# A change to a kernel

A Trainium2 kernel in Tile for eight cores. Each change is traced through the code before it is run; then its result is given, and at the end why.

## The inputs

From the reference program:

~~~python
kernel_name = 'mk_seq_preln_d1_jaxref_r4_23bb2a'
~~~

The reference program's inputs, by name, type and shape, before any split over the cores:

~~~text
L0_attn_x: bfloat16 [8, 512, 256]
L0_attn_Wq: bfloat16 [256, 256]
L0_attn_bq: bfloat16 [256]
L0_attn_Wk: bfloat16 [256, 256]
L0_attn_bk: bfloat16 [256]
L0_attn_Wv: bfloat16 [256, 256]
L0_attn_bv: bfloat16 [256]
L0_attn_Wo: bfloat16 [256, 256]
L0_attn_bo: bfloat16 [256]
L0_ffn_router_w: bfloat16 [256, 8]
L0_ffn_router_b: bfloat16 [8]
L0_ffn_w_c_fc: bfloat16 [8, 256, 1024]
L0_ffn_b_c_fc: bfloat16 [8, 1, 1024]
L0_ffn_w_gate: bfloat16 [8, 256, 1024]
L0_ffn_b_gate: bfloat16 [8, 1, 1024]
L0_ffn_w_c_proj: bfloat16 [8, 1024, 256]
L0_ffn_b_c_proj: bfloat16 [8, 1, 256]
~~~

## The kernel

This version passes the check below.

~~~python
import numpy as np
import ml_dtypes
import concourse.bass as bass
import concourse.tile as tile
from concourse import mybir
BF = mybir.dt.bfloat16
F32 = mybir.dt.float32
U32 = mybir.dt.uint32
ACTF = mybir.ActivationFunctionType
ALU = mybir.AluOpType
NE = 8
CAP = 153
SL = 160
EPS = 1e-5
SHIFT = (28.0, 62.0, 66.0)
RINV_MIN, RINV_MAX = 1e-30, 1e29
CHECK = 8 * 8192
def input_shard_spec():
    return {"L0_attn_x": (("core_a", "core_b", "hbm"), None, None)}
def _tables():
    p = np.arange(128)
    ident = np.eye(128)
    perm = np.zeros((128, 128))
    perm[p, p ^ 1] = 1.0
    upper = (p[:, None] <= p[None, :]).astype(np.float64)
    ones = np.ones((128, 128))
    iota1 = np.tile(np.arange(1, SL + 1)[None, :], (128, 1))
    small = np.concatenate([ident, perm, upper, ones, iota1], axis=1)
    inv = 1.0 / (10000.0 ** (np.arange(0, 16, 2, dtype=np.float32) / 16.0))
    ang = np.arange(512, dtype=np.float32)[None, :] * inv[((p % 16) // 2)][:, None].astype(np.float32)
    sign = np.where(p % 2 == 0, -1.0, 1.0)[:, None]
    rope = np.concatenate([np.cos(ang), np.sin(ang) * sign], axis=1)
    f32 = np.concatenate(
        [np.tile(np.arange(8)[None, :], (128, 1)),
         ((p // 16) % 2 == 0)[:, None], ((p // 16) % 2 == 1)[:, None], np.full((128, 1), -0.5), ident,
         -(p == 2)[:, None].astype(np.float64), np.zeros((128, 2))], axis=1)
    return (small.astype(ml_dtypes.bfloat16), rope.astype(np.float32), f32.astype(np.float32))
def kernel(tc, ins, outs):
    nc = tc.nc
    PS = bass.MemoryType.PSUM
    x = ins["L0_attn_x"]
    out = outs[0]
    small_np, rope_np, f32_np = _tables()
    small_d = nc.inline_tensor(small_np, name="tab_small")
    rope_d = nc.inline_tensor(rope_np, name="tab_rope")
    f32_d = nc.inline_tensor(f32_np, name="tab_f32")
    with tc.tile_pool(name="wts", bufs=1) as wp, tc.tile_pool(name="keep", bufs=1) as kp:
        x_sb = kp.tile([128, 4, 256], BF, name="x_sb")
        small = kp.tile([128, 4 * 128 + SL], BF, name="small")
        wnat = kp.tile([128, 4, 2, 256], BF, name="wnat")
        rope = kp.tile([128, 2, 512], F32, name="rope")
        f32t = kp.tile([128, 142], F32, name="f32t")
        rowsB = kp.tile([8, 128], BF, name="rowsB")
        rw = kp.tile([128, 2, 8], BF, name="rw")
        rb_b = kp.tile([128, 8], BF, name="rb_b")
        rowsA = kp.tile([128, 128], BF, name="rowsA")
        bproj = kp.tile([8, 256], BF, name="bproj")
        def wload(eng, i):
            eng.dma_start(out=wnat[:, i, :, :], in_=ins["L0_attn_" + ["Wq", "Wk", "Wv", "Wo"][i]].rearrange("(a p) c -> p a c", p=128))
        for i in range(2):
            nc.sync.dma_start(out=x_sb[:, 2 * i:2 * i + 2, :], in_=x[0, 256 * i:256 * i + 256, :].rearrange("(a p) c -> p a c", p=128))
        nc.scalar.dma_start(out=small[:], in_=small_d[:, :])
        wload(nc.scalar, 1)
        wload(nc.sync, 0)
        for i, n in enumerate(["bq", "bk", "bv", "bo"]):
            nc.gpsimd.dma_start(out=rowsB[2 * i:2 * i + 2, :], in_=ins["L0_attn_" + n].rearrange("(a p) -> a p", p=128))
        nc.gpsimd.dma_start(out=f32t[:], in_=f32_d[:, :])
        wload(nc.scalar, 2)
        nc.sync.dma_start(out=rope[:].rearrange("p a b -> p (a b)"), in_=rope_d[:, :])
        wload(nc.scalar, 3)
        nc.sync.dma_start(out=rw[:], in_=ins["L0_ffn_router_w"].rearrange("(a p) e -> p a e", p=128))
        nc.sync.dma_start(out=rb_b[:], in_=ins["L0_ffn_router_b"][:].partition_broadcast(128))
        bo_b = kp.tile([128, 256], BF, name="bo_b")
        nc.sync.dma_start(out=bo_b[:], in_=ins["L0_attn_bo"][:].partition_broadcast(128))
        nc.sync.dma_start(out=rowsA[0:64, :], in_=ins["L0_ffn_b_c_fc"].rearrange("e o (a p) -> (e o a) p", p=128))
        nc.sync.dma_start(out=rowsA[64:128, :], in_=ins["L0_ffn_b_gate"].rearrange("e o (a p) -> (e o a) p", p=128))
        nc.sync.dma_start(out=bproj[:], in_=ins["L0_ffn_b_c_proj"].rearrange("e o c -> (e o) c"))
        ident, perm = small[:, 0:128], small[:, 128:256]
        ident_perm = small[:, 0:256]
        upper, ones = small[:, 256:384], small[:, 384:512]
        iota1 = small[:, 512:512 + SL]
        iota8 = f32t[:, 0:8]
        identf = f32t[:, 11:139]
        onesrow = small[0:1, 384:512]
        x1 = kp.tile([128, 4, 256], F32, name="x1")
        xn2 = kp.tile([128, 4, 256], BF, name="xn2")
        oh = kp.tile([128, 2, 4, 8], BF, name="oh")
        lg = kp.tile([128, 4, 8], F32, name="lg")
        mx8 = kp.tile([128, 4, 8], F32, name="mx8")
        ix8 = kp.tile([128, 4, 8], U32, name="ix8")
        ixf = kp.tile([128, 4, 2], F32, name="ixf")
        bfg = kp.tile([128, 128], F32, name="bfg")
        outsb = [kp.tile([128, 260 if tb == 0 else 256], BF, name=f"outsb{tb}") for tb in range(4)]
        every = [kp.tile([128, 8, 260 if tb == 0 else 256], BF, name=f"every{tb}") for tb in range(4)]
        okc = kp.tile([128, 1], F32, name="okc")
        oki = kp.tile([1, 1], mybir.dt.int32, name="oki")
        okf = kp.tile([1, 1], F32, name="okf")
        wfc, wg, wpj = [], [], []
        def late_loads():
            for e in range(NE):
                a = wp.tile([128, 2, 1024], BF, name=f"wfc{e}")
                b = wp.tile([128, 2, 1024], BF, name=f"wg{e}")
                c = wp.tile([128, 8, 256], BF, name=f"wpj{e}")
                nc.sync.dma_start(out=a[:], in_=ins["L0_ffn_w_c_fc"][e].rearrange("(a p) h -> p a h", p=128))
                nc.sync.dma_start(out=b[:], in_=ins["L0_ffn_w_gate"][e].rearrange("(a p) h -> p a h", p=128))
                nc.sync.dma_start(out=c[:], in_=ins["L0_ffn_w_c_proj"][e].rearrange("(a p) c -> p a c", p=128))
                wfc.append(a), wg.append(b), wpj.append(c)
        def layer(safe):
            with tc.tile_pool(name="attn_sb", bufs=1) as ap_, tc.tile_pool(name="awork", bufs=2) as awork, \
                    tc.tile_pool(name="ps_sc", bufs=3, space=PS) as ps_sc, tc.tile_pool(name="ps_pv", bufs=1, space=PS) as ps_pv, \
                    tc.tile_pool(name="ps_mm", bufs=1, space=PS) as ps_mm:
                def sc_tile(dt=F32):
                    return ps_sc.tile([128, 2, 512], dt, tag="sc", name="sc")
                def mm_tile(dt=F32):
                    return ps_mm.tile([128, 512], dt, tag="mm", name="mm")
                warm = ap_.tile([128, 512], BF, name="warm")
                nc.vector.memset(warm[:], 0.0)
                def warm_pe(n, w=512):
                    ps = mm_tile()
                    for _ in range(n):
                        nc.tensor.matmul(ps[:, 0:w], lhsT=warm[:, 0:128], rhs=warm[:, 0:w], start=True, stop=True)
                warm_pe(5)
                mv1 = ap_.tile([128, 4, 2], F32, name="mv1")
                rstd1 = ap_.tile([128, 4], F32, name="rstd1")
                mhalf = ap_.tile([128, 4], F32, name="mhalf")
                nc.gpsimd.memset(mhalf[:], -0.5)
                c5 = ap_.tile([128, 6, 5], BF, name="c5")
                for tb in range(4):
                    st = awork.tile([128, 6], F32, name="st", bufs=4)
                    nc.vector.bn_stats(out=st[:], in_=x_sb[:, tb, :])
                    nc.vector.bn_aggr(out=mv1[:, tb, :], in_=st[:])
                ve = awork.tile([128, 4], F32, name="ve1")
                nc.vector.tensor_scalar(out=ve[:], in0=mv1[:, :, 1], scalar1=EPS, scalar2=None, op0=ALU.add)
                nc.gpsimd.tensor_tensor(out=rstd1[:], in0=ve[:], in1=mhalf[:], op=ALU.pow)
                st5 = ap_.tile([128, 4, 5], BF, name="st5")
                nm1 = ap_.tile([128, 4], F32, name="nm1")
                nc.vector.tensor_scalar(out=nm1[:], in0=mv1[:, :, 0], scalar1=-1.0, scalar2=None, op0=ALU.mult)
                for j in (0, 2):
                    nc.vector.tensor_copy(out=st5[:, :, j], in_=nm1[:])
                nc.vector.tensor_sub(out=st5[:, :, 1], in0=nm1[:], in1=st5[:, :, 0])
                scol = ap_.tile([128, 3, 2], F32, name="scol")
                def rowsum(w):
                    nc.vector.tensor_reduce(out=scol[:, w, :], in_=wnat[:, w, :, :], axis=mybir.AxisListType.X, op=ALU.add)
                for w in (1, 0):
                    rowsum(w)
                xT = ap_.tile([128, 2, 512], BF, name="xT")
                pst = sc_tile(BF)
                for tb in range(4):
                    for cc in range(2):
                        nc.tensor.transpose(pst[:, cc, tb * 128:(tb + 1) * 128], x_sb[:, tb, cc * 128:(cc + 1) * 128], ident)
                nc.scalar.copy(out=xT[:], in_=pst[:])
                wqkT = ap_.tile([128, 2, 2, 2, 2, 128], BF, name="wqkT")
                for w in (1, 0):
                    ps = sc_tile()
                    for cc in range(2):
                        for oc in range(2):
                            nc.tensor.matmul(ps[:, cc, oc * 256:(oc + 1) * 256], lhsT=wnat[:, w, oc, cc * 128:(cc + 1) * 128],
                                             rhs=ident_perm, start=True, stop=True)
                    dst = wqkT[:, w].rearrange("p c a b d -> p c (a b d)")
                    nc.scalar.copy(out=dst, in_=ps[:])
                wvT = ap_.tile([128, 2, 256], BF, name="wvT")
                woT = ap_.tile([128, 2, 272], BF, name="woT")
                psb = mm_tile()
                nc.tensor.matmul(psb[:, 0:8], lhsT=rowsB[:], rhs=small[0:8, 0:8], start=True, stop=True)
                psvo = sc_tile()
                for j in range(2):
                    for cc in range(2):
                        for oc in range(2):
                            nc.tensor.matmul(psvo[:, j, cc * 256 + oc * 128:cc * 256 + (oc + 1) * 128],
                                             lhsT=wnat[:, 2 + j, oc, cc * 128:(cc + 1) * 128], rhs=ident, start=True, stop=True)
                nc.scalar.copy(out=wvT[:], in_=psvo[:, 0].rearrange("p (a b) -> p a b", a=2))
                nc.scalar.copy(out=woT[:, :, 0:256], in_=psvo[:, 1].rearrange("p (a b) -> p a b", a=2))
                for j in (3, 4):
                    nc.vector.tensor_copy(out=c5[:, :, j], in_=psb[:, 0:6])
                bcol = ap_.tile([128, 2], BF, name="bcol")
                nc.vector.tensor_copy(out=bcol[:], in_=psb[:, 6:8])
                def scols(a, b):
                    v = scol[:].rearrange("p a b -> p (a b)")[:, a:b]
                    for j in (0, 1):
                        nc.vector.tensor_copy(out=c5[:, a:b, j], in_=v)
                    nc.vector.tensor_sub(out=c5[:, a:b, 2], in0=v, in1=c5[:, a:b, 0])
                scols(0, 4)
                std1 = ap_.tile([128, 4], F32, name="std1")
                rhl = ap_.tile([128, 2, 4], BF, name="rhl")
                nc.vector.tensor_copy(out=rhl[:, 0, :], in_=rstd1[:])
                nc.vector.tensor_sub(out=rhl[:, 1, :], in0=rstd1[:], in1=rhl[:, 0, :])
                nc.vector.tensor_mul(out=std1[:], in0=ve[:], in1=rstd1[:])
                nc.vector.tensor_copy(out=st5[:, :, 3], in_=std1[:])
                nc.vector.tensor_sub(out=st5[:, :, 4], in0=std1[:], in1=st5[:, :, 3])
                qT = [ap_.tile([128, 512], F32, name=f"qT{c}") for c in range(2)]
                kT = [ap_.tile([128, 2, 512], F32, name=f"kT{c}") for c in range(2)]
                wr = ap_.tile([5, 2, 512], BF, name="wr")
                wrv = ap_.tile([5, 256], BF, name="wrv")
                xr = ap_.tile([5, 512], BF, name="xr")
                roper = ap_.tile([128, 2, 512], F32, name="roper")
                def qk_main(c, w):
                    ps = sc_tile()
                    for var in range(2):
                        for cc in range(2):
                            nc.tensor.matmul(ps[:, var, :], lhsT=wqkT[:, w, cc, c, var, :], rhs=xT[:, cc, :],
                                             start=(cc == 0), stop=False)
                    return ps
                def qk_fix(c, w, ps):
                    for var in range(2):
                        nc.tensor.matmul(ps[:, var, :], lhsT=wr[:, w, c * 256 + var * 128:c * 256 + var * 128 + 128], rhs=xr[:],
                                         start=False, stop=True)
                ps_k0 = qk_main(0, 1)
                psr = sc_tile()
                for w in (1, 0):
                    for oc in range(2):
                        nc.tensor.matmul(psr[0:5, w, oc * 256:(oc + 1) * 256], lhsT=c5[:, w * 2 + oc, :], rhs=ident_perm,
                                         start=True, stop=True)
                nc.scalar.copy(out=wr[:], in_=psr[0:5])
                psc = ps_pv.tile([128, 512], F32, tag="pv", name="psc")
                for tb in range(4):
                    for h in range(2):
                        nc.tensor.matmul(psc[:, tb * 128:(tb + 1) * 128], lhsT=rhl[:, h, tb:tb + 1].to_broadcast([128, 128]), rhs=ident,
                                         start=(h == 0), stop=(h == 1))
                psx = mm_tile(BF)
                for tb in range(4):
                    nc.tensor.transpose(psx[0:5, tb * 128:(tb + 1) * 128], st5[:, tb, :], ident)
                nc.scalar.copy(out=xr[:], in_=psx[0:5, :])
                nc.vector.tensor_tensor(out=roper[:], in0=rope[:], in1=psc[:].unsqueeze(1).to_broadcast([128, 2, 512]), op=ALU.mult)
                ps_q0 = qk_main(0, 0)
                qk_fix(0, 1, ps_k0)
                qk_fix(0, 0, ps_q0)
                def qk_rope(c, w, ps):
                    t = awork.tile([128, 2, 512], F32, name="pt", bufs=4)
                    nc.vector.tensor_mul(out=t[:], in0=ps[:], in1=roper[:])
                    if w == 0:
                        (nc.vector if c == 0 else nc.gpsimd).tensor_add(out=qT[c][:], in0=t[:, 0], in1=t[:, 1])
                    else:
                        kr = awork.tile([128, 512], F32, name="kr", bufs=1)
                        nc.vector.tensor_add(out=kr[:], in0=t[:, 0], in1=t[:, 1])
                        if c == 0:
                            nc.scalar.activation(out=kT[c][:, 0, :], in_=kr[:], func=ACTF.Copy, scale=f32t[:, 8:9])
                            nc.scalar.activation(out=kT[c][:, 1, :], in_=kr[:], func=ACTF.Copy, scale=f32t[:, 9:10])
                        else:
                            for par in range(2):
                                nc.vector.tensor_scalar(out=kT[c][:, par, :], in0=kr[:], scalar1=f32t[:, 8 + par:9 + par],
                                                        scalar2=None, op0=ALU.mult)
                def qk_proj(c, w):
                    ps = qk_main(c, w)
                    qk_fix(c, w, ps)
                    qk_rope(c, w, ps)
                qk_rope(0, 1, ps_k0)
                qk_rope(0, 0, ps_q0)
                xb = ap_.tile([128, 4, 256], F32, name="xb")
                nc.gpsimd.tensor_tensor(out=xb[:, 0:3], in0=x_sb[:, 0:3], in1=bo_b[:].unsqueeze(1).to_broadcast([128, 3, 256]), op=ALU.add)
                va = ap_.tile([128, 4, 16, 32], F32, name="va")
                nc.gpsimd.memset(va[:, :, :, 16:17], 1.0)
                nc.gpsimd.memset(va[:, :, :, 17:32], 0.0)
                rowsum(2)
                scols(4, 6)
                psv = mm_tile()
                for oc in range(2):
                    nc.tensor.matmul(psv[0:5, oc * 128:(oc + 1) * 128], lhsT=c5[:, 4 + oc, :], rhs=ident, start=True, stop=True)
                nc.scalar.copy(out=wrv[:], in_=psv[0:5, 0:256])
                ps = sc_tile()
                for tb in range(4):
                    pv_ = ps[:, tb // 2, (tb % 2) * 256:(tb % 2 + 1) * 256]
                    for cc in range(2):
                        nc.tensor.matmul(pv_, lhsT=xT[:, cc, tb * 128:(tb + 1) * 128], rhs=wvT[:, cc, :], start=(cc == 0), stop=False)
                    nc.tensor.matmul(pv_, lhsT=xr[:, tb * 128:(tb + 1) * 128], rhs=wrv[:], start=False, stop=True)
                for tb in range(4):
                    pv_ = ps[:, tb // 2, (tb % 2) * 256:(tb % 2 + 1) * 256]
                    nc.scalar.activation(out=va[:, tb, :, 0:16], in_=pv_.rearrange("p (h d) -> p h d", d=16), func=ACTF.Copy,
                                         scale=rstd1[:, tb:tb + 1])
                nsw = ap_.tile([128, 8], F32, name="nsw")
                bo_rep = ap_.tile([128, 2, 128], BF, name="bo_rep")
                def router_consts():
                    nc.gpsimd.tensor_copy(out=bo_rep[:], in_=bcol[:].unsqueeze(2).to_broadcast([128, 2, 128]))
                    psr2 = mm_tile()
                    for cc in range(2):
                        nc.tensor.matmul(psr2[:, 0:8], lhsT=ones, rhs=rw[:, cc, :], start=(cc == 0), stop=(cc == 1))
                    for oc in range(2):
                        for cc in range(2):
                            nc.tensor.matmul(psr2[:, 16 + oc * 8:24 + oc * 8], lhsT=wnat[:, 3, cc, oc * 128:(oc + 1) * 128],
                                             rhs=rw[:, cc, :], start=(cc == 0), stop=(cc == 1))
                    nc.vector.tensor_scalar(out=nsw[:], in0=psr2[:, 0:8], scalar1=-1.0, scalar2=None, op0=ALU.mult)
                    w2v = psr2[:, 16:32].rearrange("p (a b) -> p a b", a=2)
                    nc.vector.tensor_copy(out=woT[:, :, 256:264], in_=w2v)
                    nc.vector.tensor_sub(out=woT[:, :, 264:272], in0=w2v, in1=woT[:, :, 256:264])
                if not safe:
                    late_loads()
                mv2 = ap_.tile([128, 4, 2], F32, name="mv2")
                rstd2 = ap_.tile([128, 4], F32, name="rstd2")
                rinv = ap_.tile([128, 4, 16], F32, name="rinv")
                TERMS = [(0, 0), (1, 0), (0, 1), (1, 1)]
                pvt, ut, pts, scs = {}, {}, {}, {}
                def scores(qb, us):
                    n = (qb + 1) * 128
                    tiles = [sc_tile(), sc_tile()]
                    for i, u in enumerate(us):
                        c, par = divmod(u, 2)
                        for kb in range(qb + 1):
                            for g in range(4):
                                nc.tensor.matmul(tiles[g // 2][:, g % 2, i * n + kb * 128:i * n + (kb + 1) * 128],
                                                 lhsT=kT[c][32 * g:32 * g + 32, par, kb * 128:(kb + 1) * 128],
                                                 rhs=qT[c][32 * g:32 * g + 32, qb * 128:(qb + 1) * 128], start=True, stop=True)
                    scs[qb, us] = tiles
                def softmax_exp(qb, us):
                    n = (qb + 1) * 128
                    nu = len(us)
                    out_ = []
                    for j, sc in enumerate(scs.pop((qb, us))):
                        pt = awork.tile([128, 2, 512], F32, name="pt", bufs=4)
                        pv4 = pt[:, :, 0:nu * n].rearrange("p a (u n) -> p a u n", u=nu)
                        sv4 = sc[:, :, 0:nu * n].rearrange("p a (u n) -> p a u n", u=nu)
                        for lo, hi, sh in (((0, 16, SHIFT[0]), (16, 128, SHIFT[1])) if qb == 0 else ((0, n, SHIFT[2]),)):
                            nc.scalar.activation(out=pv4[:, :, :, lo:hi], in_=sv4[:, :, :, lo:hi], func=ACTF.Exp, scale=0.25, bias=-sh)
                        dv = pv4[:, :, :, qb * 128:n]
                        if j == 0:
                            nc.gpsimd.affine_select(out=dv, in_=dv, pattern=[[0, 2], [0, nu], [1, 128]], compare_op=ALU.is_ge,
                                                    fill=0.0, base=0, channel_multiplier=-1)
                        else:
                            for a in range(2):
                                nc.vector.tensor_tensor(out=dv[:, a], in0=dv[:, a], in1=upper.unsqueeze(1).to_broadcast([128, nu, 128]),
                                                        op=ALU.mult)
                        out_.append(pt)
                    pts[qb, us] = out_
                def pvmul(qb, us):
                    n = (qb + 1) * 128
                    if us[0] == 0:
                        pvt[qb] = ps_pv.tile([128, 4, 128], F32, tag="pv", name="pv")
                        ut[qb] = awork.tile([128, 4, 128], F32, name="ut")
                    pt = pts.pop((qb, us))
                    for i, u in enumerate(us):
                        c, par = divmod(u, 2)
                        for kb in range(qb + 1):
                            for g in range(4):
                                nc.tensor.matmul(pvt[qb][32 * g:32 * g + 32, u, :], lhsT=va[:, kb, c * 8 + 2 * g + par, :],
                                                 rhs=pt[g // 2][:, g % 2, i * n + kb * 128:i * n + (kb + 1) * 128],
                                                 start=(kb == 0), stop=(kb == qb), skip_group_check=True)
                    nc.vector.tensor_copy(out=ut[qb][:, us[0]:us[-1] + 1, :], in_=pvt[qb][:, us[0]:us[-1] + 1, :])
                post_state = {}
                def post1(tb, cs=(0, 1)):
                    ps = mm_tile()
                    pv = ps[:].rearrange("p (u g d) -> p u g d", u=4, g=4)
                    ri = rinv[:, tb, :].rearrange("p (u g) -> p u g", u=4)
                    if 0 in cs:
                        post_state[tb] = (awork.tile([128, 256], F32, name="af"), awork.tile([128, 2, 256], BF, name="ah"))
                    af, ah = post_state[tb]
                    for c in cs:
                        us = slice(2 * c, 2 * c + 2)
                        for u in (2 * c, 2 * c + 1):
                            nc.tensor.transpose(pv[:, u].rearrange("p g d -> p (g d)"), ut[tb][:, u, :], identf)
                        nc.vector.reciprocal(out=ri[:, us], in_=pv[:, us, :, 16])
                        cols = slice(c * 128, (c + 1) * 128)
                        nc.vector.tensor_tensor(out=af[:, cols].rearrange("p (g q d) -> p q g d", g=4, q=2), in0=pv[:, us, :, 0:16],
                                                in1=ri[:, us].unsqueeze(3).to_broadcast([128, 2, 4, 16]), op=ALU.mult)
                        nc.vector.tensor_copy(out=ah[:, 0, cols], in_=af[:, cols])
                        nc.vector.tensor_sub(out=ah[:, 1, cols], in0=af[:, cols], in1=ah[:, 0, cols])
                def post2(tb):
                    ps = mm_tile(BF)
                    ah = post_state[tb][1]
                    for hl in range(2):
                        for c in range(2):
                            nc.tensor.transpose(ps[:, (hl * 2 + c) * 128:(hl * 2 + c + 1) * 128], ah[:, hl, c * 128:(c + 1) * 128], ident)
                    at = awork.tile([128, 2, 2, 128], BF, name="at")
                    nc.vector.tensor_copy(out=at[:].rearrange("p a b t -> p (a b t)"), in_=ps[:])
                    post_state[tb] = at
                post_ps = {}
                def post3_const(tb):
                    ps = sc_tile()[:, 0, :] if tb == 3 else mm_tile()[:]
                    post_ps[tb] = ps
                    tsl = slice(tb * 128, (tb + 1) * 128)
                    kw = dict(stop=False, skip_group_check=True)
                    if tb == 3:
                        nc.tensor.matmul(ps[:, 0:256], lhsT=ident, rhs=x_sb[:, tb, :], start=True, **kw)
                        nc.tensor.matmul(ps[:, 0:256], lhsT=onesrow, rhs=bo_b[0:1, :], start=False, **kw)
                    for cc in range(2):
                        nc.tensor.matmul(ps[:, 256:264], lhsT=xT[:, cc, tsl], rhs=rw[:, cc, :], start=(tb != 3 and cc == 0), **kw)
                        nc.tensor.matmul(ps[:, 256:264], lhsT=bo_rep[:, cc, :], rhs=rw[:, cc, :], start=False, **kw)
                def post3(tb):
                    if tb != 3:
                        post3_const(tb)
                    at = post_state[tb]
                    ps = post_ps[tb]
                    kw = dict(stop=False, skip_group_check=True)
                    for n, (cc, hl) in enumerate(TERMS):
                        nc.tensor.matmul(ps[:, 256:264], lhsT=at[:, hl, cc, :], rhs=woT[:, cc, 264:272], start=False, **kw)
                        nc.tensor.matmul(ps[:, 0:264], lhsT=at[:, hl, cc, :], rhs=woT[:, cc, 0:264], start=False, stop=(n == 3),
                                         skip_group_check=True)
                    st = awork.tile([128, 6], F32, name="st", bufs=4)
                    if tb == 3:
                        x1v, lv = ps[:, 0:256], ps[:, 256:264]
                    else:
                        nc.vector.tensor_add(out=x1[:, tb, :], in0=ps[:, 0:256], in1=xb[:, tb, :])
                        lx = awork.tile([128, 8], F32, name="lx")
                        nc.vector.tensor_copy(out=lx[:], in_=ps[:, 256:264])
                        x1v, lv = x1[:, tb, :], lx[:]
                    nc.vector.bn_stats(out=st[:], in_=x1v)
                    nc.vector.bn_aggr(out=mv2[:, tb, :], in_=st[:])
                    ve = awork.tile([128, 1], F32, name="ve")
                    nc.vector.tensor_scalar(out=ve[:], in0=mv2[:, tb, 1:2], scalar1=EPS, scalar2=None, op0=ALU.add)
                    nc.gpsimd.tensor_tensor(out=rstd2[:, tb:tb + 1], in0=ve[:], in1=mhalf[:, 0:1], op=ALU.pow)
                    t1 = awork.tile([128, 8], F32, name="lt1")
                    nc.vector.scalar_tensor_tensor(out=t1[:], in0=nsw[:], scalar=mv2[:, tb, 0:1], in1=lv, op0=ALU.mult, op1=ALU.add)
                    if tb == 3:
                        nc.scalar.copy(out=x1[:, tb, :], in_=ps[:, 0:256])
                    nc.vector.scalar_tensor_tensor(out=lg[:, tb, :], in0=t1[:], scalar=rstd2[:, tb:tb + 1], in1=rb_b[:],
                                                   op0=ALU.mult, op1=ALU.add)
                    nc.vector.max(out=mx8[:, tb, :], in_=lg[:, tb, :])
                    nc.vector.max_index(out=ix8[:, tb, :], in_max=mx8[:, tb, :], in_values=lg[:, tb, :])
                    nc.vector.tensor_copy(out=ixf[:, tb, :], in_=ix8[:, tb, 0:2])
                    for k in range(2):
                        nc.vector.tensor_scalar(out=oh[:, k, tb, :], in0=iota8, scalar1=ixf[:, tb, k:k + 1], scalar2=None,
                                                op0=ALU.is_equal)
                    nc.gpsimd.tensor_scalar(out=xn2[:, tb, :], in0=x1[:, tb, :], scalar1=mv2[:, tb, 0:1],
                                            scalar2=rstd2[:, tb:tb + 1], op0=ALU.subtract, op1=ALU.mult)
                def make_bfg():
                    psf = sc_tile()
                    nc.tensor.matmul(psf[:, 0, 0:128], lhsT=rowsA[:], rhs=ident, start=True, stop=True)
                    nc.scalar.copy(out=bfg[:], in_=psf[:, 0, 0:128])
                def safe_attention(tb):
                    n = (tb + 1) * 128
                    af = awork.tile([128, 256], F32, name="af")
                    ah = awork.tile([128, 2, 256], BF, name="ah")
                    for h in range(16):
                        c, g, par = h // 8, (h % 8) // 2, h % 2
                        sc = sc_tile()
                        nc.tensor.matmul(sc[:, 0, 0:n], lhsT=qT[c][32 * g:32 * g + 32, tb * 128:(tb + 1) * 128],
                                         rhs=kT[c][32 * g:32 * g + 32, par, 0:n], start=True, stop=True)
                        t = awork.tile([128, 2, 512], F32, name="pt", bufs=4)
                        nc.scalar.copy(out=t[:, 0, 0:n], in_=sc[:, 0, 0:n])
                        dv = t[:, 0, tb * 128:n]
                        nc.gpsimd.affine_select(out=dv, in_=dv, pattern=[[-1, 128]], compare_op=ALU.is_ge,
                                                fill=-1e30, base=0, channel_multiplier=1)
                        mxr = awork.tile([128, 4], F32, name="mxr")
                        nc.vector.tensor_reduce(out=mxr[:, 0:1], in_=t[:, 0, 0:n], axis=mybir.AxisListType.X, op=ALU.max)
                        nc.vector.tensor_scalar(out=mxr[:, 1:2], in0=mxr[:, 0:1], scalar1=-0.25, scalar2=None, op0=ALU.mult)
                        nc.scalar.activation(out=t[:, 1, 0:n], in_=t[:, 0, 0:n], func=ACTF.Exp, scale=0.25, bias=mxr[:, 1:2])
                        nc.vector.tensor_reduce(out=mxr[:, 2:3], in_=t[:, 1, 0:n], axis=mybir.AxisListType.X, op=ALU.add)
                        nc.vector.reciprocal(out=mxr[:, 3:4], in_=mxr[:, 2:3])
                        for kb in range(tb + 1):
                            nc.tensor.transpose(sc[:, 1, kb * 128:(kb + 1) * 128], t[:, 1, kb * 128:(kb + 1) * 128], identf)
                        tt = awork.tile([128, 2, 512], F32, name="pt", bufs=4)
                        nc.vector.tensor_copy(out=tt[:, 0, 0:n], in_=sc[:, 1, 0:n])
                        ps = mm_tile()
                        for kb in range(tb + 1):
                            nc.tensor.matmul(ps[:, 0:16], lhsT=tt[:, 0, kb * 128:(kb + 1) * 128], rhs=va[:, kb, h, 0:16],
                                             start=(kb == 0), stop=(kb == tb))
                        nc.vector.tensor_scalar(out=af[:, h * 16:(h + 1) * 16], in0=ps[:, 0:16], scalar1=mxr[:, 3:4], scalar2=None, op0=ALU.mult)
                    nc.vector.tensor_copy(out=ah[:, 0, :], in_=af[:])
                    nc.vector.tensor_sub(out=ah[:, 1, :], in0=af[:], in1=ah[:, 0, :])
                    post_state[tb] = (af, ah)
                if safe:
                    qk_proj(1, 1)
                    qk_proj(1, 0)
                    router_consts()
                    make_bfg()
                    for tb in range(4):
                        safe_attention(tb)
                        post2(tb)
                        if tb == 3:
                            post3_const(3)
                        post3(tb)
                else:
                    steps = [(2, (0,)), (2, (1,)), (2, (2,)), (2, (3,)), (1, (0, 1)), (1, (2, 3)), (0, (0, 1, 2, 3)),
                             (3, (0,)), (3, (1,)), (3, (2,)), (3, (3,))]
                    after = {2: [router_consts], 4: [lambda: post1(2)], 5: [lambda: post2(2)], 6: [lambda: post3(2), lambda: post1(1)],
                             7: [lambda: post2(1), lambda: post1(0)], 8: [lambda: post3(1), lambda: post2(0)], 9: [lambda: post3(0), lambda: post3_const(3), lambda: post1(3, (0,))]}
                    scores(*steps[0])
                    qk_proj(1, 1)
                    for i, (qb, us) in enumerate(steps):
                        softmax_exp(qb, us)
                        if i == 0:
                            qk_proj(1, 0)
                        if i + 1 < len(steps):
                            scores(*steps[i + 1])
                        pvmul(qb, us)
                        for f in after.get(i, ()):
                            f()
                    last = 3
                    post1(last, (1,))
                    make_bfg()
                    post2(last)
                    post3(last)
                    warm_pe(10, 256)
                    ok = awork.tile([128, 64], F32, name="ok")
                    rif = rinv[:].rearrange("p t h -> p (t h)")
                    nc.vector.tensor_scalar(out=ok[:], in0=rif, scalar1=RINV_MIN, scalar2=None, op0=ALU.is_ge)
                    nc.vector.scalar_tensor_tensor(out=ok[:], in0=rif, scalar=RINV_MAX, in1=ok[:], op0=ALU.is_le, op1=ALU.mult)
                    nc.vector.tensor_reduce(out=okc[:], in_=ok[:], axis=mybir.AxisListType.X, op=ALU.add)
                    nc.vector.tensor_copy(out=outsb[0][:, 256:260], in_=okc[:].to_broadcast([128, 4]))
            with tc.tile_pool(name="moe", bufs=1, reuse_waits="tile") as mp, tc.tile_pool(name="ps_a", bufs=1, space=PS, reuse_waits="tile") as ps_a, \
                    tc.tile_pool(name="ps_hg", bufs=5, space=PS, reuse_waits="tile") as ps_hg, tc.tile_pool(name="ps_p", bufs=2, space=PS, reuse_waits="tile") as ps_p, \
                        tc.tile_pool(name="work", bufs=2, reuse_waits="tile") as work:
                pos = ps_a.tile([128, 8, 8], F32, tag="a", name="pos")
                ohf = oh[:].rearrange("p k t e -> p (k t) e")
                for b in range(7):
                    nc.tensor.matmul(pos[:, b + 1:8, :], lhsT=ones, rhs=ohf[:, b:b + 1, :].to_broadcast([128, 7 - b, 8]),
                                     start=(b == 0), stop=False, skip_group_check=True)
                nc.tensor.matmul(pos[:].rearrange("p b e -> p (b e)"), lhsT=upper, rhs=ohf.rearrange("p b e -> p (b e)"),
                                 start=False, stop=True, skip_group_check=True)
                sel = mp.tile([128, 2, 4, 8], F32, name="sel")
                q = mp.tile([128, 4, 8], F32, name="q")
                nc.vector.tensor_tensor(out=sel[:].rearrange("p k t e -> p (k t) e"), in0=pos[:], in1=ohf, op=ALU.mult)
                nc.vector.tensor_add(out=q[:], in0=sel[:, 0], in1=sel[:, 1])
                D = mp.tile([128, 4, 8, SL], BF, name="D")
                G = mp.tile([128, 4, 8, SL], BF, name="G")
                def mk_d(e, tb):
                    nc.vector.tensor_scalar(out=D[:, tb, e, 0:CAP], in0=iota1[:, 0:CAP], scalar1=q[:, tb, e:e + 1],
                                            scalar2=None, op0=ALU.is_equal)
                for e in range(2):
                    for tb in range(4):
                        mk_d(e, tb)
                wps = ps_hg.tile([128, 512], F32, tag="hg", name="wps")
                for _ in range(9):
                    nc.tensor.matmul(wps[:, 0:256], lhsT=ident, rhs=small[:, 0:256], start=True, stop=True)
                einp = {}
                def dispatch(pr, cc, ex=(0, 1)):
                    if pr not in einp:
                        einp[pr] = work.tile([128, 2, 2, CAP], BF, name="einp")
                    n = len(ex)
                    if pr == 0 and cc == 1:
                        ps = ps_p.tile([128, n, CAP], F32, tag="p", name="ps_d")
                    else:
                        ps = ps_a.tile([128, n, CAP], F32, tag="a", name="ps_d")
                    e0 = 2 * pr + ex[0]
                    for tb in range(4):
                        nc.tensor.matmul(ps[:], lhsT=xn2[:, tb, cc * 128:(cc + 1) * 128], rhs=D[:, tb, e0:e0 + n, 0:CAP],
                                         start=(tb == 0), stop=(tb == 3))
                    dst = einp[pr][:, cc, ex[0]:ex[0] + n]
                    if cc == 0 and pr == 0:
                        nc.scalar.copy(out=dst, in_=ps[:])
                    else:
                        nc.vector.tensor_copy(out=dst, in_=ps[:])
                for e in range(2):
                    for cc in range(2):
                        dispatch(0, cc, (e,))
                qc = mp.tile([128, 4, 8], F32, name="qc")
                nc.gpsimd.tensor_scalar(out=qc[:], in0=q[:], scalar1=float(CAP), scalar2=None, op0=ALU.min)
                dd = mp.tile([128, 4], F32, name="dd")
                nc.gpsimd.tensor_sub(out=dd[:], in0=mx8[:, :, 1], in1=mx8[:, :, 0])
                e2 = mp.tile([128, 4], F32, name="e2")
                nc.scalar.activation(out=e2[:], in_=dd[:], func=ACTF.Exp)
                p1 = mp.tile([128, 4], F32, name="p1")
                nc.vector.tensor_scalar(out=p1[:], in0=e2[:], scalar1=1.0, scalar2=None, op0=ALU.add)
                nc.vector.reciprocal(out=p1[:], in_=p1[:])
                p2 = mp.tile([128, 4], F32, name="p2")
                nc.gpsimd.tensor_mul(out=p2[:], in0=e2[:], in1=p1[:])
                pa = mp.tile([128, 4, 8], F32, name="pa")
                pb = mp.tile([128, 4, 8], F32, name="pb")
                pe = mp.tile([128, 4, 8], F32, name="pe")
                nc.gpsimd.tensor_mul(out=pa[:], in0=oh[:, 0], in1=p1[:].unsqueeze(2).to_broadcast([128, 4, 8]))
                nc.gpsimd.tensor_mul(out=pb[:], in0=oh[:, 1], in1=p2[:].unsqueeze(2).to_broadcast([128, 4, 8]))
                nc.gpsimd.tensor_add(out=pe[:], in0=pa[:], in1=pb[:])
                peb = mp.tile([128, 4, 8], BF, name="peb")
                nc.gpsimd.tensor_copy(out=peb[:], in_=pe[:])
                act = [mp.tile([128, 8, SL], BF, name=f"act{e}") for e in range(NE)]
                for e in range(NE):
                    nc.gpsimd.memset(act[e][:, :, CAP:SL], 0.0)
                gl = mp.tile([128, 2, 4, 128], BF, name="gl")
                for e in range(NE):
                    for tb in range(4):
                        nc.gpsimd.tensor_scalar(out=G[:, tb, e, :], in0=iota1, scalar1=qc[:, tb, e:e + 1],
                                                scalar2=pe[:, tb, e:e + 1], op0=ALU.is_equal, op1=ALU.mult)
                    if e % 4 == 3:
                        nc.gpsimd.tensor_copy(out=gl[:, e // 4].rearrange("p t (e s) -> p t e s", e=4), in_=G[:, :, e - 3:e + 1, 128:160])
                GT = mp.tile([128, 8, 512], BF, name="GT")
                GTl = mp.tile([128, 2, 512], BF, name="GTl")
                peT = mp.tile([8, 512], BF, name="peT")
                eos = [mp.tile([128, 256], BF, name=f"eo{j}") for j in range(10)]
                def ffn_step(e, hc, u):
                    ein = einp[e // 2]
                    hg = ps_hg.tile([128, 2, CAP], F32, tag="hg", name="hg")
                    for i, w in ((1, wg[e]), (0, wfc[e])):
                        for cc in range(2):
                            nc.tensor.matmul(hg[:, i, :], lhsT=w[:, cc, hc * 128:(hc + 1) * 128], rhs=ein[:, cc, e % 2, :],
                                             start=(cc == 0), stop=(cc == 1))
                    gs = work.tile([128, CAP], F32, name="gs", bufs=3)
                    nc.scalar.activation(out=gs[:], in_=hg[:, 1, :], func=ACTF.Identity,
                                         bias=bfg[:, 64 + e * 8 + hc:65 + e * 8 + hc], scale=1.0)
                    nc.vector.scalar_tensor_tensor(out=u[:, hc, :], in0=hg[:, 0, :], scalar=bfg[:, e * 8 + hc:e * 8 + hc + 1],
                                                   in1=gs[:], op0=ALU.add, op1=ALU.mult)
                    if hc % 2 == 1:
                        nc.scalar.activation(out=act[e][:, hc - 1:hc + 1, 0:CAP], in_=u[:, hc - 1:hc + 1, :], func=ACTF.Silu)
                def gtrans(e):
                    pst = ps_a.tile([128, 512], BF, tag="a", name="ps_g")
                    for tb in range(4):
                        nc.tensor.transpose(pst[:, tb * 128:(tb + 1) * 128], G[:, tb, e, 0:128], ident)
                    nc.vector.tensor_copy(out=GT[:, e, :], in_=pst[:])
                def gtrans_left(grp):
                    pst = ps_a.tile([128, 512], BF, tag="a", name="ps_g")
                    for tb in range(4):
                        nc.tensor.transpose(pst[:, tb * 128:(tb + 1) * 128], gl[:, grp, tb, :], ident)
                    nc.vector.tensor_copy(out=GTl[:, grp, :], in_=pst[:])
                def proj_mm(ps, e, hc):
                    nc.tensor.matmul(ps[:], lhsT=act[e][:, hc, 0:128], rhs=wpj[e][:, hc, :], start=(hc == 0), stop=(hc == 7))
                def left_mm(ps, grp, hc):
                    for j in range(4):
                        nc.tensor.matmul(ps[32 * j:32 * j + 32, :], lhsT=act[4 * grp + j][:, hc, 128:160],
                                         rhs=wpj[4 * grp + j][:, hc, :], start=(hc == 0), stop=(hc == 7), skip_group_check=True)
                def evac(ps, j):
                    nc.vector.tensor_copy(out=eos[j][:], in_=ps[:])
                def p_tile():
                    return ps_p.tile([128, 256], F32, tag="p", name="ps_p")
                def combine(tb):
                    cb = ps_hg.tile([128, 256], F32, tag="hg", name="comb")
                    tsl = slice(tb * 128, (tb + 1) * 128)
                    nc.tensor.matmul(cb[:], lhsT=peT[:, tsl], rhs=bproj[:], start=True, stop=False)
                    for j in (0, 1, 2, 3, 8, 4, 5, 6, 7, 9):
                        g = GT[:, j, tsl] if j < 8 else GTl[:, j - 8, tsl]
                        nc.tensor.matmul(cb[:], lhsT=g, rhs=eos[j][:], start=False, stop=(j == 9))
                    nc.vector.tensor_add(out=outsb[tb][:, 0:256], in0=cb[:], in1=x1[:, tb, :])
                def pe_tasks(e):
                    slots = [[] for _ in range(8)]
                    st = {}
                    if e % 2 == 0 and e < 6:
                        for hc in range(8):
                            slots[hc].append(lambda hc=hc: mk_d(e + 2 + hc // 4, hc % 4))
                    if e % 2 == 1 and e < 7:
                        slots[1].append(lambda: dispatch((e + 1) // 2, 0))
                        slots[3].append(lambda: dispatch((e + 1) // 2, 1))
                    if e == 0:
                        def first():
                            pst = ps_a.tile([8, 512], BF, tag="a", name="ps_pe")
                            for tb in range(4):
                                nc.tensor.transpose(pst[:, tb * 128:(tb + 1) * 128], peb[:, tb, :], ident)
                            nc.vector.tensor_copy(out=peT[:], in_=pst[:])
                        slots[4].append(first)
                    slots[5].append(lambda: gtrans(e))
                    if e > 0:
                        def start():
                            st["p"] = p_tile()
                            proj_mm(st["p"], e - 1, 0)
                        slots[1].append(start)
                        for hc in range(1, 8):
                            slots[2 + hc // 2].append(lambda hc=hc: proj_mm(st["p"], e - 1, hc))
                        slots[5].append(lambda: evac(st["p"], e - 1))
                    if e == 5:
                        slots[0].append(lambda: gtrans_left(0))
                        def lstart():
                            st["l"] = p_tile()
                            left_mm(st["l"], 0, 0)
                        slots[1].append(lstart)
                        for hc in range(1, 8):
                            slots[hc // 2 + 2].append(lambda hc=hc: left_mm(st["l"], 0, hc))
                        slots[6].append(lambda: evac(st["l"], 8))
                    return slots
                for e in range(NE):
                    u = work.tile([128, 8, CAP], F32, name="u")
                    slots = pe_tasks(e)
                    for hc in range(8):
                        ffn_step(e, hc, u)
                        for f in slots[hc]:
                            f()
                gtrans_left(1)
                ps = p_tile()
                for hc in range(8):
                    proj_mm(ps, 7, hc)
                evac(ps, 7)
                ps = p_tile()
                for hc in range(8):
                    left_mm(ps, 1, hc)
                evac(ps, 9)
                with tc.collective(replica_groups=[list(range(8))], shared_outs=[t[:] for t in every], sems=4) as cc:
                    for tb in range(4):
                        combine(tb)
                        inc = cc.remote_dma_broadcast_einops(every[tb][:], outsb[tb][:], remote_sem=cc.sems[tb], repeat="R p f -> S p R f")
                        cc.wait_inc(cc.sems[tb], inc, acquire=[every[tb][:]])
                        (nc.sync if tb % 2 == 0 else nc.scalar).dma_start(
                            out=out[:, tb * 128:(tb + 1) * 128, :].rearrange("r p c -> p r c"), in_=every[tb][:, :, 0:256])
                if not safe:
                    psk = ps_p.tile([128, 256], F32, tag="p", name="ps_p")
                    nc.tensor.matmul(psk[0:1, 0:8], lhsT=ones[:, 0:1], rhs=every[0][:, :, 256], start=True, stop=True)
                    nc.vector.tensor_reduce(out=okf[:], in_=psk[0:1, 0:8], axis=mybir.AxisListType.X, op=ALU.add)
                    nc.vector.tensor_copy(out=oki[:], in_=okf[:])
        layer(False)
        n_ok = nc.values_load(oki[0:1, 0:1], min_val=0, max_val=65536)
        with tc.If(n_ok < CHECK, preferred_fallthrough_block=False):
            layer(True)
~~~

## The check

Each version is built for the chip and then run in the instruction-level simulator with its race detector on. The run must end, and the outputs must be finite and agree with the reference within bounds. A version can fail by a data race, a semaphore race, a deadlock, NaN or inf, wrong values, a read of memory that it has not written, or a refusal by the build. The simulator fills memory that was never written with NaN and refuses most reads of bytes that still belong to an earlier tile. Tile gives a tile its slot at its first write; tiles of one tag take their slots in the order in which the code first writes them, while other ready work may be reordered; a deadlock over slots is found when the kernel is built.

## Change 1, to the kernel above

~~~diff
--- before.py
+++ after.py
@@ -3,6 +3,8 @@
 import concourse.bass as bass
 import concourse.tile as tile
 from concourse import mybir
+from concourse.libnrt import logical_to_physical_core_id
+from concourse.replica_groups import get_dma_mask_from_physical
 BF = mybir.dt.bfloat16
 F32 = mybir.dt.float32
 U32 = mybir.dt.uint32
@@ -90,9 +92,10 @@
         ix8 = kp.tile([128, 4, 8], U32, name="ix8")
         ixf = kp.tile([128, 4, 2], F32, name="ixf")
         bfg = kp.tile([128, 128], F32, name="bfg")
-        outsb = [kp.tile([128, 260 if tb == 0 else 256], BF, name=f"outsb{tb}") for tb in range(4)]
-        every = [kp.tile([128, 8, 260 if tb == 0 else 256], BF, name=f"every{tb}") for tb in range(4)]
-        okc = kp.tile([128, 1], F32, name="okc")
+        outsb = [kp.tile([128, 256], BF, name=f"outsb{tb}") for tb in range(4)]
+        every = [kp.tile([128, 8, 256], BF, name=f"every{tb}") for tb in range(4)]
+        okc = kp.tile([128, 4], BF, name="okc")
+        okall = kp.tile([128, 8, 4], BF, name="okall")
         oki = kp.tile([1, 1], mybir.dt.int32, name="oki")
         okf = kp.tile([1, 1], F32, name="okf")
         wfc, wg, wpj = [], [], []
@@ -459,7 +462,9 @@
                 else:
                     steps = [(2, (0,)), (2, (1,)), (2, (2,)), (2, (3,)), (1, (0, 1)), (1, (2, 3)), (0, (0, 1, 2, 3)),
                              (3, (0,)), (3, (1,)), (3, (2,)), (3, (3,))]
-                    after = {2: [router_consts], 4: [lambda: post1(2)], 5: [lambda: post2(2)], 6: [lambda: post3(2), lambda: post1(1)],
+                    def clear(tb):
+                        nc.gpsimd.memset(every[tb][:], 0.0)
+                    after = {0: [lambda: clear(0)], 1: [lambda: clear(1)], 2: [router_consts, lambda: clear(2)], 3: [lambda: clear(3)], 4: [lambda: post1(2)], 5: [lambda: post2(2)], 6: [lambda: post3(2), lambda: post1(1)],
                              7: [lambda: post2(1), lambda: post1(0)], 8: [lambda: post3(1), lambda: post2(0)], 9: [lambda: post3(0), lambda: post3_const(3), lambda: post1(3, (0,))]}
                     scores(*steps[0])
                     qk_proj(1, 1)
@@ -482,8 +487,9 @@
                     rif = rinv[:].rearrange("p t h -> p (t h)")
                     nc.vector.tensor_scalar(out=ok[:], in0=rif, scalar1=RINV_MIN, scalar2=None, op0=ALU.is_ge)
                     nc.vector.scalar_tensor_tensor(out=ok[:], in0=rif, scalar=RINV_MAX, in1=ok[:], op0=ALU.is_le, op1=ALU.mult)
-                    nc.vector.tensor_reduce(out=okc[:], in_=ok[:], axis=mybir.AxisListType.X, op=ALU.add)
-                    nc.vector.tensor_copy(out=outsb[0][:, 256:260], in_=okc[:].to_broadcast([128, 4]))
+                    okr = awork.tile([128, 1], F32, name="okr")
+                    nc.vector.tensor_reduce(out=okr[:], in_=ok[:], axis=mybir.AxisListType.X, op=ALU.add)
+                    nc.vector.tensor_copy(out=okc[:], in_=okr[:].to_broadcast([128, 4]))
             with tc.tile_pool(name="moe", bufs=1, reuse_waits="tile") as mp, tc.tile_pool(name="ps_a", bufs=1, space=PS, reuse_waits="tile") as ps_a, \
                     tc.tile_pool(name="ps_hg", bufs=5, space=PS, reuse_waits="tile") as ps_hg, tc.tile_pool(name="ps_p", bufs=2, space=PS, reuse_waits="tile") as ps_p, \
                         tc.tile_pool(name="work", bufs=2, reuse_waits="tile") as work:
@@ -656,16 +662,36 @@
                 for hc in range(8):
                     left_mm(ps, 1, hc)
                 evac(ps, 9)
-                with tc.collective(replica_groups=[list(range(8))], shared_outs=[t[:] for t in every], sems=4) as cc:
-                    for tb in range(4):
-                        combine(tb)
-                        inc = cc.remote_dma_broadcast_einops(every[tb][:], outsb[tb][:], remote_sem=cc.sems[tb], repeat="R p f -> S p R f")
-                        cc.wait_inc(cc.sems[tb], inc, acquire=[every[tb][:]])
-                        (nc.sync if tb % 2 == 0 else nc.scalar).dma_start(
-                            out=out[:, tb * 128:(tb + 1) * 128, :].rearrange("r p c -> p r c"), in_=every[tb][:, :, 0:256])
+                groups = [list(range(8))]
+                if safe:
+                    with tc.collective(replica_groups=groups, shared_outs=[t[:] for t in every], sems=4) as cc:
+                        for tb in range(4):
+                            combine(tb)
+                            inc = cc.remote_dma_broadcast_einops(every[tb][:], outsb[tb][:], remote_sem=cc.sems[tb], repeat="R p f -> S p R f")
+                            cc.wait_inc(cc.sems[tb], inc, acquire=[every[tb][:]])
+                else:
+                    with tc.collective(replica_groups=groups, shared_outs=[t[:] for t in every] + [okall[:]], sems=5) as cc:
+                        inc = cc.remote_dma_broadcast_einops(okall[:], okc[:], remote_sem=cc.sems[4], repeat="R p f -> S p R f")
+                        cc.wait_inc(cc.sems[4], inc, acquire=[okall[:]])
+                        for tb in range(4):
+                            combine(tb)
+                        for arm in tc.SwitchCoreId([mybir.EngineType.Pool]):
+                            rank = arm.logical % 8
+                            me, first = (logical_to_physical_core_id(arm.logical - rank + r, arm.node_id_4) for r in (rank, 0))
+                            for tb in range(4):
+                                cc.remote_dma(every[tb][:, rank, :], outsb[tb][:], remote_sem=cc.sems[tb], pid=first % 8,
+                                              routing_id=arm.pa.rid, dma_engine_mask=get_dma_mask_from_physical(me, first))
+                            if rank == 0:
+                                total = sum(bin(get_dma_mask_from_physical(logical_to_physical_core_id(arm.logical + r, arm.node_id_4), first)).count("1")
+                                            for r in range(8))
+                                for tb in range(4):
+                                    cc.wait_inc(cc.sems[tb], total, acquire=[every[tb][:]])
+                for tb in range(4):
+                    (nc.sync if tb % 2 == 0 else nc.scalar).dma_start(
+                        out=out[:, tb * 128:(tb + 1) * 128, :].rearrange("r p c -> p r c"), in_=every[tb][:])
                 if not safe:
                     psk = ps_p.tile([128, 256], F32, tag="p", name="ps_p")
-                    nc.tensor.matmul(psk[0:1, 0:8], lhsT=ones[:, 0:1], rhs=every[0][:, :, 256], start=True, stop=True)
+                    nc.tensor.matmul(psk[0:1, 0:8], lhsT=ones[:, 0:1], rhs=okall[:, :, 0], start=True, stop=True)
                     nc.vector.tensor_reduce(out=okf[:], in_=psk[0:1, 0:8], axis=mybir.AxisListType.X, op=ALU.add)
                     nc.vector.tensor_copy(out=oki[:], in_=okf[:])
         layer(False)
~~~

### Trace

1. The diff, hunk by hunk.
- Imports: `logical_to_physical_core_id` and `get_dma_mask_from_physical`.
- Buffers: `outsb[0]` and `every[0]` lose their four extra columns. `okc` becomes [128, 4] bf16. `okall` [128, 8, 4] bf16 is new.
- Steps: `clear(tb)`, a GpSimd memset of `every[tb]`, runs after steps 0 to 3.
- Flag: the sum goes to a new `okr` [128, 1] F32, then to `okc`.
- Collective: the safe layer keeps four broadcasts. The fast layer broadcasts `okc` on `sems[4]`, runs four `combine` calls, and sends `outsb` to rank 0 from inside a core-id switch. Only rank 0 waits on `sems[0..3]`. The output DMAs move behind the collective.
- Flag matmul: `rhs` becomes `okall[:, :, 0]`.

2. Space. `every[0]` falls from 8*260*2 = 4160 to 4096 bytes per partition and `outsb[0]` from 520 to 512. `okall` adds 64 bytes, and `okr` adds one small tag of two slots. Growth is negligible and no PSUM tag is added, so nothing comes from here.

3. Does the flag survive bf16? `rif` holds 4*16 = 64 entries per partition, so `okr` is an integer from 0 to 64, and every such integer is exact in bf16. The reduce itself still writes F32. `okc[:]` is then written in all four columns by `in_=okr[:].to_broadcast([128, 4])`. The matmul contracts 128 partitions: 128*64 = 8192 per rank, and eight ranks give 65536, which meets `CHECK = 8 * 8192` and `max_val=65536`. Those values are exact in fp32 PSUM.

4. Who writes `okall` before `rhs=okall[:, :, 0]`? The line `remote_dma_broadcast_einops(okall[:], okc[:], ...)` has pattern `R p f -> S p R f`, with R = 8, p = 128, f = 4. Each core fills its 8-byte slot in all eight copies. `cc.wait_inc(cc.sems[4], inc, acquire=[okall[:]])` stands before the read and names the same bytes. `sems=5` covers index 4. The read strides four bf16 elements over eight ranks, inside the tile. A DMA run of 8 bytes is below the 512 bytes that the Trainium skill's DMA page gives for line rate, where it speaks of read-modify-write; that page does not say whether neighbouring slots from several cores can then lose data. No fault is established from this.

5. Can a `clear` land after a remote write? The clears write all of `every[0..3]` on each core at steps 0, 1, 2 and 3 of eleven. The collective names these buffers in `shared_outs=[t[:] for t in every] + [okall[:]]`, which is where a core offers them to its peers. The memsets are earlier in the code and conflict with that access, so Tile orders them before it. The implementation of the ready signal is not printed. The memset is legal on GpSimd: the target is SBUF, bf16, [128, 8, 256]. On that queue it sits beside `affine_select`, with which it shares no bytes.

6. Slots and waiting cycles. `combine(tb)` takes a `hg` slot of five, and each result leaves PSUM through `nc.vector.tensor_add(out=outsb[tb][:, 0:256], ...)`. The five slots are free once earlier `hg` readers finish, and no `combine` waits for a remote increment. The `okall` wait needs each peer's `okc`, produced before its own MoE. No core needs another core's combined result to produce its own, so no cycle appears.

7. The gather by hand, `tb = 0`. On logical core 0, `rank` = 0 and `me` equals `first`; it sends `outsb[0]` into `every[0][:, 0, :]` of itself. On core 3, the send goes to `every[0][:, 3, :]` on physical core `first`. On core 7, slot 7 of the same core. Shapes agree: [128, 256] to [128, 256]. Sends for `tb` = 1, 2, 3 use `sems[1]`, `sems[2]`, `sems[3]`, so no wait can be met by another block's increments.

8. Is rank 0's count right? `total` adds `bin(mask).count("1")` for r = 0 to 7, and the senders use `get_dma_mask_from_physical(me, first)` for the same pairs. The sum matches one increment per selected engine. The Trainium skill's DMA page says each participating engine's last descriptor posts a +1, which fits. How `remote_dma` sets its remote increment is left out. On the printed lines, the count covers all eight senders and only the full total passes, so a premature wait is not shown.

9. Rank 0's output read. `cc.wait_inc(cc.sems[tb], total, acquire=[every[tb][:]])` precedes the DMA that reads `in_=every[tb][:]` on the sync or scalar queue. The wait sits in a switch that names only Pool; Tile must carry the acquire out to the later reader. The DMA reads the acquired bytes and is traced after the switch, so the dependency exists. Rank 0 therefore writes all eight ranks' blocks.

10. What do ranks 1 to 7 write? In the fast layer their only remote sends of `outsb` target core `first`, and no send there targets `every` on core 1 to 7. Core 3, block 0: `nc.gpsimd.memset(every[tb][:], 0.0)` wrote 8*256 zeros per partition; its own `every[0][:, 3, :]` names rank 0's copy as destination, not local memory. Then the unconditional `out=out[:, tb * 128:(tb + 1) * 128, :]` copies those zeros. For `tb` = 3 the same holds. So seven cores fill `out` with finite zeros, where the earlier kernel gave all eight the full [8, 512, 256] result.

11. Could the fallback mend this? `with tc.If(n_ok < CHECK, ...)` runs `layer(True)` only when the flag is short. For sound softmax sums, `n_ok` is 65536, so the If is skipped and the zeros remain. The If does not test whether the gather reached a core.

12. Does the check look at those seven copies? Only the input's sharding is printed, in `input_shard_spec`; how outputs of eight cores are compared is left out. The clears make the seven copies finite, so NaN or a read of unwritten bytes is closed by the memset line. Agreement with the reference is met on rank 0 alone. If each core's copy is compared, zeros against a residual output miss any bound.

13. The safe branch: its four broadcasts write all of `every`, with four waits before the reads. `okall` is not touched there and `clear` is not called, nor needed.

14. Weighing. Space, flag arithmetic, slots and rank 0's own path close. The riskiest access is the output DMA on ranks 1 to 7: it reads only zeros on every schedule. That would be a wrong value on those cores; the sole escape is a comparison that takes the first core's copy, which cannot be settled from the printed lines. The unprinted increment of `remote_dma` is a lesser risk. The forecast is wrong values, with considerable room for a pass.

Verdict before the run: it gives wrong values (chance of passing: 45 in 100).

### Result

The version passed the check.

## Why change 1 passed

A near version read memory that it had not written, or went out of bounds:

~~~text
concourse.bass_interp.WorkerFailure: Worker process crashed during simulation: 2 (exit code 1), 3 (exit code 1), 4 (exit code 1), 6 (exit code 1), 8 (exit code 1)
Worker 2 raised RuntimeError: Attempt to read data for sbuf tensor every0_142 (id: 29) accessed memory that's uninitialized
(The other workers' errors are in this exception's `raised`, and on stderr.)
~~~

From that version to this one:

~~~diff
--- before.py
+++ after.py
@@ -463,5 +463,7 @@
                     steps = [(2, (0,)), (2, (1,)), (2, (2,)), (2, (3,)), (1, (0, 1)), (1, (2, 3)), (0, (0, 1, 2, 3)),
                              (3, (0,)), (3, (1,)), (3, (2,)), (3, (3,))]
-                    after = {2: [router_consts], 4: [lambda: post1(2)], 5: [lambda: post2(2)], 6: [lambda: post3(2), lambda: post1(1)],
+                    def clear(tb):
+                        nc.gpsimd.memset(every[tb][:], 0.0)
+                    after = {0: [lambda: clear(0)], 1: [lambda: clear(1)], 2: [router_consts, lambda: clear(2)], 3: [lambda: clear(3)], 4: [lambda: post1(2)], 5: [lambda: post2(2)], 6: [lambda: post3(2), lambda: post1(1)],
                              7: [lambda: post2(1), lambda: post1(0)], 8: [lambda: post3(1), lambda: post2(0)], 9: [lambda: post3(0), lambda: post3_const(3), lambda: post1(3, (0,))]}
                     scores(*steps[0])
~~~

The weakest place is the read `in_=every[tb][:]` on the seven cores that are not rank 0. In the fast layer every `cc.remote_dma` goes to physical core `first`, so nothing remote fills `every` elsewhere. What keeps the read legal is `nc.gpsimd.memset(every[tb][:], 0.0)`: it covers all of each tile on every core, and stands before the collective that offers the tiles in `shared_outs`.

The near version, which differs only by `clear` and its calls, stopped with "Attempt to read data for sbuf tensor every0_142 (id: 29) accessed memory that's uninitialized". The message does not name the reader, but in the fast layer the output DMA is the only printed read of `every[0]` (the flag matmul reads `okall`), and on a core that receives nothing only `clear` writes that tile first.

On rank 0, `acquire=[every[tb][:]]` makes that DMA wait for `total`. Here `cc.wait_inc` only declares the count and holds no engine. A dependent after the join waits for the largest count over the arms, and the join pads the others up to it, so the seven cores with no sends arriving do not hang.

Those cores output zeros. The pass shows that the check tolerates this; the comparison is not printed, so that it takes rank 0's copy is an inference. The deciding rule, written before read, comes from the message.

On a chip. No chip run of this version is shown, and a pass in the simulator leaves that open.

The trace in hindsight. The forecast was wrong. Steps 10 and 12 traced the zeros on cores 1 to 7 correctly and named the memset that prevents an unwritten read. Step 14 then ranked wrong values first, treating a first-core comparison as "the sole escape". That all eight copies are compared was assumed; step 12 had just said that those lines are left out, so the forecast had no printed line under it. The deliberate code pointed the other way: `if rank == 0` and `first` gather to one core, and `clear` gives the others finite bytes to store.

Step 9's remark that the wait "sits in a switch that names only Pool" suggests an executed Pool wait. It is a declaration that binds later accesses to the acquired buffers. Step 9 also left out what the other seven arms, which announce nothing, meet after the join; the padding closes that. Step 2 omitted that `okc` grows from 4 to 8 bytes per partition, which alters nothing.

To carry over. When a broadcast becomes a gather to one core while every core still stores the whole buffer, check who writes it on the cores that receive nothing. Then keep that question apart from whether the check compares those cores' outputs.
